# A change to a kernel

A Trainium2 kernel in raw Bass for eight cores. Each change is traced through the code before it is run; then its result is given, and at the end why.

## The inputs

From the reference program:

~~~python
kernel_name = 'mk_adj_preln_d2_adj_r2_28f679'
~~~

The reference program's inputs, by name, type and shape, before any split over the cores:

~~~text
x: float32 [3327, 512]
adj: float32 [3327, 3327]
L0_gnn_weight: float32 [512, 512]
L0_gnn_bias: float32 [512]
L1_gnn_rel_pair_index: int32 [10000, 2]
L1_gnn_Wq: float32 [512, 512]
L1_gnn_bq: float32 [512]
L1_gnn_Wk: float32 [512, 512]
L1_gnn_bk: float32 [512]
~~~

## The kernel

This version passes the check below. Parts that the changes do not touch are left out, as marked.

~~~python
from contextlib import ExitStack
import concourse.bass as bass
import concourse.mybir as mybir
import numpy as np
ALU = mybir.AluOpType
ACT = mybir.ActivationFunctionType
AX = mybir.AxisListType
F32 = mybir.dt.float32
F16 = mybir.dt.float16
BF16 = mybir.dt.bfloat16
I32 = mybir.dt.int32
U32 = mybir.dt.uint32
CORES = 8
P = 128
BANK = 512
N, D = 3327, 512
C = D // P
T = -(-N // P)
NP = T * P
R = -(-N // CORES)
BLOCKS = [(b, min(P, R - b)) for b in range(0, R, P)]
FIRST_ROWS = [min(c * R, N - R) for c in range(CORES)]
HEADS = 8
DK = D // HEADS
PAIRS = 10000
EPS = 1e-5
PARTS = 4
PART_ROWS = P // PARTS
PART_COLS = D // PARTS
assert BLOCKS[-1][1] == PART_ROWS
MASKED = 1e30
SELF_SCORE = 1e-7
GROUP = P
GROUPS = NP // GROUP
H_SCALE = 8.0
ADJ_SCALE = 256.0
G_SCALE = 0.5
W_SCALE = 64.0
def spans(sizes):
    firsts = [sum(sizes[:k]) for k in range(len(sizes))]
    return list(zip(firsts, sizes)), [k for k, n in enumerate(sizes) for _ in range(n)]
LOADS, LOAD_OF = spans([1] * 8 + [2] * 9)
STEPS, STEP_OF = spans([1] * 8 + [2] * 9)
LEAD = 3
COUNTS = {9: (0, 2), 10: (2, 2), 11: (4, 2), 13: (6, 2), 14: (8, 2)}
LATE_COUNTS = [(10, 9), (19, 7)]
CHUNKS = [*COUNTS.values(), *LATE_COUNTS]
RING = 8
H_RING = 4
WARM_UP = 16
W_LOAD = 11
W_STEP = 11
W_OPS = 2
assert (len(STEPS) - W_STEP) * W_OPS == 3 * C
assert all(sum(n for _, n in parts) == T for parts in (LOADS, STEPS, CHUNKS))
def gnn_kernel(nc, dram):
    with ExitStack() as ctx:
        own = {
            "x1": ctx.enter_context(nc.sbuf_tensor("x1_own", [P, len(BLOCKS), D], F32)),
            "h2": ctx.enter_context(nc.sbuf_tensor("h2_own", [P, len(BLOCKS), D], F32)),
            "x1_last": ctx.enter_context(nc.sbuf_tensor("x1_last", [P, PART_COLS], F32)),
            "h2_last": ctx.enter_context(nc.sbuf_tensor("h2_last", [P, PART_COLS], F32)),
            "rstd": ctx.enter_context(nc.sbuf_tensor("rstd_own", [P, len(BLOCKS)], F32)),
            "flag": ctx.enter_context(nc.sbuf_tensor("flag", [1, 1], I32)),
        }
        psum = ctx.enter_context(nc.psum_tensor("psum", [P, 8, BANK], F32))
        own["h2_acc"] = [psum[:, bank, :] for bank in (2, 3, C)]
        stored = [ctx.enter_context(nc.semaphore(f"stored{b}")) for b in range(len(BLOCKS))]
        flag_made = ctx.enter_context(nc.semaphore("flag_made"))
        unpacked = ctx.enter_context(nc.semaphore("unpacked"))
        h2_kept = ctx.enter_context(nc.semaphore("h2_kept"))
        engines = (nc.sync, nc.gpsimd, nc.scalar, nc.vector, nc.tensor)
        finish_rows = own_rows(nc, dram, own, psum, stored, flag_made, ctx)
        for engine in engines:
            engine.br("rows_end")
        with nc.body("general_path"):
            for engine in engines:
                for b in range(len(BLOCKS)):
                    engine.wait_ge(stored[b], 16)
            last = len(BLOCKS) - 1
            for b in range(last):
                nc.vector.tensor_scalar(own["h2"][:, b, :], own["h2_acc"][b], own["rstd"][:, b:b + 1], None, ALU.mult)
            ins = nc.vector.tensor_scalar(own["h2_last"][:], own["h2_last"][:], own["rstd"][:, last:], None, ALU.mult)
            ins.then_inc(h2_kept, 1)
            for engine in engines:
                engine.wait_ge(h2_kept, 1)
            for name in ("x1", "h2"):
                for q in range(PARTS):
                    nc.sync.dma_start(own[name][0:PART_ROWS, len(BLOCKS) - 1, q * PART_COLS:(q + 1) * PART_COLS],
                                      own[name + "_last"][q * PART_ROWS:(q + 1) * PART_ROWS, :]).then_inc(unpacked, 16)
            for engine in engines:
                engine.wait_ge(unpacked, 16 * 2 * PARTS)
            with ExitStack() as full:
                h2_all = full.enter_context(nc.sbuf_tensor("h2_all", [P, T, D], F32))
                kT = full.enter_context(nc.sbuf_tensor("kT", [P, C, NP], F32))
# ... lines 96 to 100 left out
        for engine in engines:
            engine.wait_ge(flag_made, 1)
        ones_found = nc.values_load(own["flag"][0:1, 0:1], min_val=0, max_val=2 * P * T * R,
                                     skip_runtime_bounds_check_because="it is a sum over elements of adj")
        for engine in engines:
            engine.br_cond(ones_found > 0, "general_path", "rows_done")
        nc.switch_bb("rows_done")
        for b in range(len(BLOCKS)):
            nc.sync.wait_ge(stored[b], 16)
def own_rows(nc, dram, own, psum, stored, flag_made, ctx):
    with ExitStack() as buffers:
        def sb(name, shape, dt):
            return buffers.enter_context(nc.sbuf_tensor(name, shape, dt))
        def sem(name):
            return ctx.enter_context(nc.semaphore(name))
        x1, h2, flag = own["x1"], own["h2"], own["flag"]
# ... lines 117 to 122 left out
        g_hi = sb("g_hi", [P, C, R], F16)
        g_lo = sb("g_lo", [P, C, R], F16)
        w_raw = sb("w_raw", [P, C, D], F32)
        w_hi = sb("w_hi", [P, C, D], F16)
        w_lo = sb("w_lo", [P, C, D], F16)
        bias = sb("bias", [P, D], F32)
        rows_out = sb("rows_out", [P, len(BLOCKS) - 1, D], F32)
        x1_last, h2_last = own["x1_last"], own["h2_last"]
        bias_last = sb("bias_last", [P, PART_COLS], F32)
        rows_last = sb("rows_last", [P, PART_COLS], F32)
        spread_last = sb("spread_last", [P, 6], F32)
        own_part = sb("own_part", [P, PARTS, 6], F32)
        spread_parts = sb("spread_parts", [P, PARTS + 1, 6], F32)
        same_row = sb("same_row", [P, P], F32)
        SETS = T + len(BLOCKS)
        bn6 = sb("bn6", [P, SETS, 2, 6], F32)
        mv = sb("mv", [P, SETS, 2], F32)
        turn = sb("turn", [P, T, 2], F32)
        rstd = sb("rstd", [P, T], F32)
        line = sb("line", [P, T, 2], F32)
        minus_mean = sb("minus_mean", [P, len(BLOCKS)], F32)
        rstd_own = own["rstd"]
        minus_half = sb("minus_half", [P, max(n for _, n in STEPS)], F32)
# ... lines 146 to 152 left out
        h32 = [psum[:, C + k, :] for k in range(H_RING)]
        flag_acc = psum[0:1, 0, 0:1]
        h2_acc = own["h2_acc"]
        LAST = len(BLOCKS) - 1
        ROW_ORDER = [0, 1, LAST, 2]
        PLACE = {b: k for k, b in enumerate(ROW_ORDER)}
        HALF_COLS = [slice(0, D // 2), slice(D // 2, D)]
        HALF_ROWS = [slice(0, R // 2), slice(R // 2, R)]
        last_product = psum[:, C + LAST, 0:PART_COLS]
        spread_acc = psum[:, 1, 0:(PARTS + 1) * 6]
        def part(q):
            return slice(q * PART_ROWS, (q + 1) * PART_ROWS), slice(q * PART_COLS, (q + 1) * PART_COLS)
        def product(b):
            return psum[:, C + b, :]
        x_in = [sem(f"x_in{g}") for g in range(len(LOADS))]
        adj_in = [sem(f"adj_in{g}") for g in range(len(LOADS))]
        w_in = sem("w_in")
        bias_in = sem("bias_in")
        last_in = sem("last_in")
        part_zeroed = sem("part_zeroed")
        own_part_made = sem("own_part_made")
# ... lines 174 to 179 left out
        var_done = sem("var_done")
        eps_zeroed = sem("eps_zeroed")
        eps_laid = sem("eps_laid")
        scale_laid = sem("scale_laid")
        mean_turned = sem("mean_turned")
        rstd_done = sem("rstd_done")
# ... lines 186 to 198 left out
        w_hi_made = sem("w_hi_made")
        w_lo_made = sem("w_lo_made")
        bias_added = sem("bias_added")
        product_done = sem("product_done")
        link = sem("dve_link")
        h2_made = sem("h2_made")
        rows_made = [sem(f"rows_made{b}") for b in range(len(BLOCKS))]
        act_counted = sem("act_counted")
        act_warm = sem("act_warm")
        last_done = sem("last_done")
        ones_summed = sem("ones_summed")
        ones_total = sem("ones_total")
        def load_first_x(engine, half):
            cols = HALF_COLS[half]
            engine.dma_start(x[:, 0, cols], dram["x_own"][:, 0, cols]).then_inc(x_in[0], 16)
        def load_first_adj(engine, half):
            cols = HALF_ROWS[half]
            engine.dma_start(adjT[:, 0, cols], dram["adjT_own"][:, 0, cols]).then_inc(adj_in[0], 16)
        def load_x(g):
            first, n = LOADS[g]
            nc.sync.dma_start(x[:, first:first + n, :], dram["x_own"][:, first:first + n, :]).then_inc(x_in[g], 16)
        def load_adj(g):
            first, n = LOADS[g]
            nc.sync.dma_start(adjT[:, first:first + n, :], dram["adjT_own"][:, first:first + n, :]
                              ).then_inc(adj_in[g], 16)
        def sync_loads(sp):
# ... lines 225 to 235 left out
            for q in range(PARTS):
                of, cols = part(q)
                sp.dma_start(x1_last[of, :], dram["x_own"][0:PART_ROWS, LAST, cols]).then_inc(last_in, 16)
                sp.dma_start(bias_last[of, :], dram["b0"].rearrange("(a d) -> a d", a=1)[:, cols].broadcast_to(
                    [PART_ROWS, PART_COLS])).then_inc(last_in, 16)
        def store_block(engine, b):
            first, rows = BLOCKS[b]
            engine.wait_ge(rows_made[b], 1)
            engine.dma_start(dram["out"][first:first + rows, :], rows_out[0:rows, b, :]).then_inc(stored[b], 16)
        def sync_stores(sp):
            store_block(sp, 0)
            first, rows = BLOCKS[-1]
            sp.wait_ge(rows_made[LAST], 1)
            sp.dma_start(dram["out"][first:first + rows, :].rearrange("r (q j) -> q r j", q=PARTS), rows_last[:]
                         ).then_inc(stored[LAST], 16)
            store_block(sp, 1)
        def scales(pool, s):
            t, n = STEPS[s]
            of = slice(t, t + n)
            pool.wait_ge(var_done, s + 1)
            nc.gpsimd.tensor_scalar(turn[:, of, 1], mv[:, of, 0], -H_SCALE, 1.0, ALU.mult, ALU.mult
                                    ).then_inc(mean_turned, 1)
            nc.gpsimd.tensor_tensor(rstd[:, of], mv[:, of, 1], minus_half[:, 0:n], ALU.pow).then_inc(rstd_done, 1)
            pool.wait_ge(mean_turned, s + 1)
            pool.wait_ge(rstd_done, s + 1)
            nc.gpsimd.tensor_tensor(line[:, of, :], turn[:, of, :],
                                    rstd[:, of].rearrange("p (n a) -> p n a", a=1).broadcast_to([P, n, 2]), ALU.mult
                                    ).then_inc(stat_done, 1)
        def row_scales(pool, b):
            pool.wait_ge(var_done, len(STEPS) + PLACE[b] + 1)
            if b < LAST:
                nc.gpsimd.tensor_scalar(minus_mean[:, b:b + 1], mv[:, T + b, 0:1], -1.0, 1.0, ALU.mult, ALU.mult
                                        ).then_inc(mean_turned, 1)
            nc.gpsimd.tensor_tensor(rstd_own[:, b:b + 1], mv[:, T + b, 1:2], minus_half[:, 0:1], ALU.pow
                                    ).then_inc(rstd_done, 1)
        def pool_tiles(pool):
            def split_weight(k, part):
                if part == 0:
                    pool.wait_ge(w_in, 16)
                    nc.gpsimd.tensor_scalar(w_raw[:, k, :], w_raw[:, k, :], W_SCALE, 1.0, ALU.mult, ALU.mult
                                            ).then_inc(w_scaled, 1)
                elif part == 1:
                    pool.wait_ge(w_scaled, k + 1)
                    nc.gpsimd.tensor_scalar(w_hi[:, k, :], w_raw[:, k, :], 1.0, 1.0, ALU.mult, ALU.mult
                                            ).then_inc(w_hi_made, 1)
                else:
                    pool.wait_ge(w_hi_made, k + 1)
                    nc.gpsimd.tensor_tensor(w_lo[:, k, :], w_raw[:, k, :], w_hi[:, k, :], ALU.subtract
                                            ).then_inc(w_lo_made, 1)
            nc.gpsimd.memset(minus_half[:], -0.5).then_inc(half_made, 1)
            nc.gpsimd.memset(same_row[:], 0.0).then_inc(same_row_made, 1)
            for k, d in enumerate(range(1 - PARTS, PARTS)):
                pool.wait_ge(same_row_made, k + 1)
                nc.gpsimd.affine_select(out=same_row[:], in_=same_row[:], compare_op=ALU.not_equal, fill=1.0,
                                        base=d * PART_ROWS, pattern=[[-1, P]], channel_multiplier=1
                                        ).then_inc(same_row_made, 1)
            nc.gpsimd.memset(turn[:, :, 0], H_SCALE).then_inc(scale_laid, 1)
            pool.wait_ge(half_made, 1)
            pool.wait_ge(scale_laid, 1)
            for s in range(len(STEPS)):
                scales(pool, s)
                for i in range((s - W_STEP) * W_OPS, (s - W_STEP + 1) * W_OPS):
                    if i >= 0:
                        split_weight(i // 3, i % 3)
            pool.wait_ge(bias_in, 16)
            for b in range(LAST):
                nc.gpsimd.tensor_tensor(x1[:, b, :], x[:, b, :], bias[:], ALU.add).then_inc(bias_added, 1)
            pool.wait_ge(last_in, 16 * 2 * PARTS)
            nc.gpsimd.tensor_tensor(x1_last[:], x1_last[:], bias_last[:], ALU.add).then_inc(bias_added, 1)
        def pool_rows(pool):
            for b in ROW_ORDER:
                row_scales(pool, b)
        act_counts = [0]
        def count_ones(act, chunk):
            first, n = chunk
            if act_counts[0] > 0:
                act.wait_ge(act_counted, act_counts[0])
            k = CHUNKS.index(chunk)
            nc.scalar.activation(sign[:, 0:n, :], adjT[:, first:first + n, :], ACT.Sign, bias=minus_limit[:],
                                 accum_out=ones_seen[:, k:k + 1]).then_inc(act_counted, 1)
            act_counts[0] += 1
        def act_tiles(act):
            def make_h(t):
                act.wait_ge(stat_done, STEP_OF[t] + 1)
                if t >= H_RING:
                    act.wait_ge(h_lo_made, STEP_OF[t - H_RING] + 1)
                nc.scalar.activation(h32[t % H_RING], x[:, t, :], ACT.Relu, bias=line[:, t, 1:2],
                                     scale=line[:, t, 0:1]).then_inc(h_made, 1)
            def ring_free(t, n):
                if t >= RING:
                    act.wait_ge(tile_used, STEP_OF[t + n - 1 - RING] + 1)
            def h_high(s):
                t, n = STEPS[s]
                ring_free(t, n)
                act.wait_ge(h_made, t + n - 1)
                bank, slot = C + t % H_RING, t % RING
                nc.scalar.activation(h_hi[:, slot:slot + n, :], psum[:, bank:bank + n, :], ACT.Copy
                                     ).then_inc(h_hi_made, 1)
            def adj_high(s):
                t, n = STEPS[s]
                ring_free(t, n)
                for g in range(LOAD_OF[t], LOAD_OF[t + n - 1] + 1):
                    act.wait_ge(adj_in[g], 16 if g > 0 else 16 * len(HALF_ROWS))
                slot = t % RING
                nc.scalar.activation(a_hi[:, slot:slot + n, :], adjT[:, t:t + n, :], ACT.Copy,
                                     scale=ADJ_SCALE).then_inc(a_hi_made, 1)
            load_first_x(act, 1)
            load_first_adj(act, 1)
            act.wait_ge(constants, 1)
            nc.scalar.activation(sign[:, 0, 0:1], ones[:], ACT.Copy)
            adj_high(0)
            act.wait_ge(stat_done, 1)
            nc.scalar.activation(h_hi[:, 0, :], x[:, 0, :], ACT.Relu, bias=line[:, 0, 1:2],
                                 scale=line[:, 0, 0:1]).then_inc(h_hi_made, 1)
# ... lines 350 to 356 left out
                    count_ones(act, COUNTS[s])
            count_ones(act, LATE_COUNTS[0])
            for c in range(C):
                act.wait_ge(g_done, c + 1)
                nc.scalar.activation(g_hi[:, c, :], g_acc[c], ACT.Copy,
                                     scale=G_SCALE / (ADJ_SCALE * H_SCALE)).then_inc(g_hi_made, 1)
        def act_rows(act):
            act.wait_ge(act_counted, len(CHUNKS) - 1)
            nc.scalar.activation(sign[:, 0, 0:1], ones[:], ACT.Copy).then_inc(act_warm, 1)
            act.wait_ge(act_warm, 1)
            for b in range(LAST):
                act.wait_ge(mean_turned, len(STEPS) + b + 1)
                nc.scalar.activation(h2_acc[b], x1[:, b, :], ACT.Relu, bias=minus_mean[:, b:b + 1]).then_inc(h2_made, 1)
                if b == 0:
                    count_ones(act, LATE_COUNTS[1])
            store_block(act, LAST - 1)
        def dve_tiles(dve):
            def x_spread(t):
                dve.wait_ge(x_in[LOAD_OF[t]], 16 if t > 0 else 16 * len(HALF_COLS))
                nc.vector.bn_stats(bn6[:, t, 0, :], x[:, t, :]).then_inc(spread_done, 1)
            def x_variances(s):
                first, n = STEPS[s]
                dve.wait_ge(spread_done, first + n)
                for k in range(first, first + n):
                    ins = nc.vector.bn_aggr(mv[:, k, :], bn6[:, k].rearrange("p a n -> p (a n)"))
                ins.then_inc(var_done, 1)
            def adj_low(s):
                t, n = STEPS[s]
                slot = t % RING
                dve.wait_ge(a_hi_made, s + 1)
                nc.vector.scalar_tensor_tensor(out=a_lo[:, slot:slot + n, :], in0=adjT[:, t:t + n, :],
                                               scalar=ADJ_SCALE, in1=a_hi[:, slot:slot + n, :], op0=ALU.mult,
                                               op1=ALU.subtract).then_inc(a_lo_made, 1)
            def first_h():
                dve.wait_ge(stat_done, 1)
                nc.vector.tensor_scalar(h32[0], x[:, 0, :], mv[:, 0, 0:1], line[:, 0, 0:1], ALU.subtract, ALU.mult
                                        ).then_inc(first_h_made, 1)
            def first_h_low():
                dve.wait_ge(h_hi_made, 1)
                dve.wait_ge(first_h_made, 1)
                nc.vector.scalar_tensor_tensor(out=h_lo[:, 0, :], in0=h32[0], scalar=0.0, in1=h_hi[:, 0, :],
                                               op0=ALU.max, op1=ALU.subtract).then_inc(h_lo_made, 1)
            def h_low(s):
                t, n = STEPS[s]
                bank, slot = C + t % H_RING, t % RING
                dve.wait_ge(h_hi_made, s + 1)
                dve.wait_ge(h_made, t + n - 1)
                nc.vector.tensor_tensor(h_lo[:, slot:slot + n, :], psum[:, bank:bank + n, :],
                                        h_hi[:, slot:slot + n, :], ALU.subtract).then_inc(h_lo_made, 1)
            nc.vector.memset(zeros[:], 0.0).then_inc(zeros_made, 1)
            nc.vector.memset(ones[:], 1.0)
            nc.vector.memset(minus_limit[:], 2.0 ** -24 - 1.0).then_inc(constants, 1)
            nc.vector.memset(bn6[:, :, 1, :], 0.0).then_inc(eps_zeroed, 1)
            nc.vector.memset(spread_parts[:, PARTS, :], 0.0).then_inc(eps_zeroed, 1)
            nc.vector.memset(own_part[:], 0.0).then_inc(part_zeroed, 1)
            dve.wait_ge(eps_zeroed, 2)
            nc.vector.memset(bn6[:, :, 1, 2], EPS * D)
            nc.vector.memset(spread_parts[:, PARTS, 2:3], EPS * D / PARTS).then_inc(eps_laid, 1)
            dve.wait_ge(part_zeroed, 1)
            for q in range(PARTS):
                ins = nc.vector.memset(own_part[part(q)[0], q, :], 1.0)
            ins.then_inc(own_part_made, 1)
            x_spread(0)
            dve.wait_ge(eps_laid, 1)
# ... lines 421 to 445 left out
        def dve_rows(dve):
            links = [0]
            def linked(ins):
                links[0] += 1
                ins.then_inc(link, 1)
                dve.wait_ge(link, links[0])
            def add_product(b):
                linked(nc.vector.scalar_tensor_tensor(out=x1[:, b, :], in0=product(b), scalar=1.0 / (G_SCALE * W_SCALE),
                                                      in1=x1[:, b, :], op0=ALU.mult, op1=ALU.add))
            def row_variances(b):
                dve.wait_ge(product_done, b + 1)
                add_product(b)
                linked(nc.vector.bn_stats(bn6[:, T + b, 0, :], x1[:, b, :]))
                nc.vector.bn_aggr(mv[:, T + b, :], bn6[:, T + b].rearrange("p a n -> p (a n)")).then_inc(var_done, 1)
            def add_rows(b):
                dve.wait_ge(h2_made, b + 1)
                dve.wait_ge(rstd_done, len(STEPS) + PLACE[b] + 1)
                nc.vector.scalar_tensor_tensor(out=rows_out[:, b, :], in0=h2_acc[b], scalar=rstd_own[:, b:b + 1],
                                               in1=x1[:, b, :], op0=ALU.mult, op1=ALU.add).then_inc(rows_made[b], 1)
            for c in range(C):
                dve.wait_ge(g_hi_made, c + 1)
                nc.vector.scalar_tensor_tensor(out=g_lo[:, c, :], in0=g_acc[c], scalar=G_SCALE / (ADJ_SCALE * H_SCALE),
                                               in1=g_hi[:, c, :], op0=ALU.mult,
                                               op1=ALU.subtract).then_inc(g_lo_made, 1)
            dve.wait_ge(bias_added, len(BLOCKS))
            row_variances(0)
            dve.wait_ge(last_done, 1)
            linked(nc.vector.scalar_tensor_tensor(out=x1_last[:], in0=last_product, scalar=1.0 / (G_SCALE * W_SCALE),
                                                  in1=x1_last[:], op0=ALU.mult, op1=ALU.add))
            linked(nc.vector.bn_stats(spread_last[:], x1_last[:]))
            dve.wait_ge(own_part_made, 1)
            nc.vector.tensor_tensor(spread_parts[:, 0:PARTS, :],
                                    spread_last[:].rearrange("p (a n) -> p a n", a=1).broadcast_to([P, PARTS, 6]),
                                    own_part[:], ALU.mult).then_inc(parts_spread, 1)
            add_rows(0)
            row_variances(1)
            dve.wait_ge(parts_joined, 1)
            nc.vector.bn_aggr(mv[:, T + LAST, :], spread_acc).then_inc(var_done, 1)
            dve.wait_ge(var_done, len(STEPS) + PLACE[LAST] + 1)
            linked(nc.vector.tensor_scalar(h2_last[:], x1_last[:], mv[:, T + LAST, 0:1], 0.0, ALU.subtract, ALU.max))
            row_variances(2)
            dve.wait_ge(act_counted, len(CHUNKS))
            nc.vector.tensor_reduce(ones_of_row[:], ones_seen[:], AX.X, ALU.add).then_inc(ones_summed, 1)
            dve.wait_ge(rstd_done, len(STEPS) + PLACE[LAST] + 1)
            nc.vector.scalar_tensor_tensor(out=rows_last[:], in0=h2_last[:], scalar=rstd_own[:, LAST:], in1=x1_last[:],
                                           op0=ALU.mult, op1=ALU.add).then_inc(rows_made[LAST], 1)
            add_rows(1)
            add_rows(2)
            dve.wait_ge(ones_total, 1)
            nc.vector.tensor_scalar(flag[0:1, 0:1], flag_acc, float(P * T * R), None, ALU.add).then_inc(flag_made, 1)
        def pe_products(pe):
            def times_high(t, c):
                hi = h_hi[:, t % RING, c * P:(c + 1) * P]
                nc.tensor.matmul(g_acc[c], hi, a_hi[:, t % RING, :], start=(t == 0), stop=False)
                nc.tensor.matmul(g_acc[c], hi, a_lo[:, t % RING, :], start=False, stop=False)
            def times_low(t, c):
                return nc.tensor.matmul(g_acc[c], h_lo[:, t % RING, c * P:(c + 1) * P], a_hi[:, t % RING, :],
                                        start=False, stop=(t == T - 1))
# ... lines 504 to 506 left out
            for s, (t, n) in enumerate(STEPS[:-1]):
# ... lines 508 to 513 left out
                for k in range(t, t + n):
                    for c in range(C):
                        mm = times_low(k, c)
                mm.then_inc(tile_used, 1)
            t, n = STEPS[-1]
            pe.wait_ge(h_hi_made, len(STEPS))
            pe.wait_ge(a_lo_made, len(STEPS))
            for c in range(C):
                for k in range(t, t + n):
                    times_high(k, c)
                if c == 0:
                    pe.wait_ge(h_lo_made, len(STEPS))
                for k in range(t, t + n):
                    mm = times_low(k, c)
                mm.then_inc(g_done, 1)
            pe.wait_ge(w_lo_made, C)
            def first_times_weight():
                of = slice(*BLOCKS[0])
                for k in range(C):
                    pe.wait_ge(g_hi_made, k + 1)
                    nc.tensor.matmul(product(0), g_hi[:, k, of], w_hi[:, k, :], start=(k == 0), stop=False)
                    nc.tensor.matmul(product(0), g_hi[:, k, of], w_lo[:, k, :], start=False, stop=False)
                    pe.wait_ge(g_lo_made, k + 1)
                    mm = nc.tensor.matmul(product(0), g_lo[:, k, of], w_hi[:, k, :], start=False, stop=(k == C - 1))
                mm.then_inc(product_done, 1)
            def high_times_weight(b):
                first, rows = BLOCKS[b]
                for k in range(C):
                    hi = g_hi[:, k, first:first + rows]
                    nc.tensor.matmul(product(b), hi, w_hi[:, k, :], start=(k == 0), stop=False)
                    nc.tensor.matmul(product(b), hi, w_lo[:, k, :], start=False, stop=False)
            def low_times_weight(b):
                first, rows = BLOCKS[b]
                for k in range(C):
                    mm = nc.tensor.matmul(product(b), g_lo[:, k, first:first + rows], w_hi[:, k, :], start=False,
                                          stop=(k == C - 1))
                mm.then_inc(product_done, 1)
            first_times_weight()
            first, rows = BLOCKS[LAST]
            for k in range(C):
                for g, w in ((g_hi, w_hi), (g_hi, w_lo), (g_lo, w_hi)):
                    for q in range(PARTS):
                        of, cols = part(q)
                        mm = nc.tensor.matmul(last_product[of, :], g[:, k, first:first + rows], w[:, k, cols],
                                              start=(k == 0 and w is w_hi and g is g_hi),
                                              stop=(k == C - 1 and g is g_lo))
            mm.then_inc(last_done, 1)
            high_times_weight(1)
            low_times_weight(1)
            pe.wait_ge(same_row_made, 2 * PARTS)
            pe.wait_ge(parts_spread, 1)
            nc.tensor.matmul(spread_acc, same_row[:], spread_parts[:].rearrange("p q n -> p (q n)"), start=True, stop=True
                             ).then_inc(parts_joined, 1)
            high_times_weight(2)
            low_times_weight(2)
            pe.wait_ge(constants, 1)
            pe.wait_ge(ones_summed, 1)
            nc.tensor.matmul(flag_acc, ones_of_row[:], ones[:], start=True, stop=True).then_inc(ones_total, 1)
        sync_loads(nc.sync)
        pool_tiles(nc.gpsimd)
        act_tiles(nc.scalar)
        dve_tiles(nc.vector)
        pe_products(nc.tensor)
        def finish_rows():
            sync_stores(nc.sync)
            pool_rows(nc.gpsimd)
            act_rows(nc.scalar)
            dve_rows(nc.vector)
        return finish_rows
def all_keys(nc, dram, psum, h2_all, kT):
    HALF = T // 2
    assert T % 2 == 0
    with ExitStack() as ctx:
        def sb(name, shape, dt):
            return ctx.enter_context(nc.sbuf_tensor(name, shape, dt))
        def sem(name):
            return ctx.enter_context(nc.semaphore(name))
# ... lines 591 to 596 left out
        bias = sb("all_bias", [P, D], F32)
# ... lines 598 to 601 left out
        mv = sb("all_mv", [P, 2], F32)
        var_eps = sb("all_var_eps", [P, 1], F32)
        minus_mean = sb("all_minus_mean", [P, 1], F32)
# ... lines 605 to 617 left out
        var_done = sem("all_var_done")
# ... lines 619 to 626 left out
        h2_made = sem("all_h2_made")
# ... lines 628 to 633 left out
        def _(sp):
# ... lines 635 to 637 left out
            sp.dma_start(bk[:], dram["bk"]).then_inc(inputs_in, 16)
            sp.dma_start(bias[:], dram["b0"].rearrange("(a d) -> a d", a=1).broadcast_to([P, D])).then_inc(inputs_in, 16)
            for j in range(GROUPS):
                for half in range(2):
                    if j + half > 0:
                        sp.wait_ge(half_used, 2 * j + half)
                    sp.dma_start(adjT[:], dram["adjT_all"][j, :, half * HALF:(half + 1) * HALF, :]).then_inc(half_in, 16)
                for t in range(j * GROUP // P, (j + 1) * GROUP // P):
                    if t > 0:
                        sp.wait_ge(h2_made, t)
                    sp.dma_start(row[:], dram["x_all"][:, t, :]).then_inc(row_in, 16)
        @block.gpsimd
        def _(pool):
# ... lines 651 to 656 left out
            def step(ins):
                steps[0] += 1
                ins.then_inc(pool_step, 1)
                pool.wait_ge(pool_step, steps[0])
            pool.wait_ge(ident_made, 1)
            for s in range(2 * T):
                pool.wait_ge(var_done, s + 1)
                nc.gpsimd.tensor_scalar(minus_mean[:], mv[:, 0:1], -1.0, 1.0, ALU.mult, ALU.mult)
                step(nc.gpsimd.tensor_scalar(var_eps[:], mv[:, 1:2], EPS, 1.0, ALU.add, ALU.mult))
                if s > 0:
                    if s <= T:
                        pool.wait_ge(h_made, s)
                    else:
                        pool.wait_ge(h2_made, s - T)
                step(nc.gpsimd.tensor_tensor(rstd[:], var_eps[:], minus_half[:], ALU.pow))
                nc.gpsimd.tensor_tensor(nmr[:], minus_mean[:], rstd[:], ALU.mult).then_inc(stat_done, 1)
        @block.scalar
        def _(act):
            for t in range(T):
                act.wait_ge(stat_done, t + 1)
                nc.scalar.activation(h[:, t, :], h[:, t, :], ACT.Relu, bias=nmr[:], scale=rstd[:]).then_inc(h_made, 1)
            for j in range(GROUPS):
                act.wait_ge(half_used, 2 * (j + 1))
                if j > 0:
                    act.wait_ge(row_done, j * GROUP // P)
                for c in range(C):
                    ins = nc.scalar.activation(gT[:, c, :], g_acc[c], ACT.Copy)
                ins.then_inc(g_kept, 1)
                for t in range(j * GROUP // P, (j + 1) * GROUP // P):
                    act.wait_ge(stat_done, T + t + 1)
                    nc.scalar.activation(h2_all[:, t, :], row[:], ACT.Relu, bias=nmr[:], scale=rstd[:]).then_inc(h2_made, 1)
                    act.wait_ge(h2_turned, t + 1)
                    if t > 0:
                        act.wait_ge(k_done, t)
                    nc.scalar.activation(h2T[:].rearrange("p c n -> p (c n)"), turned, ACT.Copy).then_inc(h2T_kept, 1)
        @block.vector
        def _(dve):
            def spreads(values, s):
                nc.vector.bn_stats(bn6[:], values).then_inc(spread, 1)
                dve.wait_ge(spread, s + 1)
                if s > 0:
                    dve.wait_ge(stat_done, s)
                nc.vector.bn_aggr(mv[:], bn6[:]).then_inc(var_done, 1)
                dve.wait_ge(var_done, s + 1)
            dve.wait_ge(x_in, 16)
            for t in range(T):
                spreads(h[:, t, :], t)
            dve.wait_ge(inputs_in, 16 * 4)
            for t in range(T):
                dve.wait_ge(row_in, 16 * (t + 1))
                nc.vector.tensor_tensor(row[:], row[:], bias[:], ALU.add).then_inc(x_added, 1)
                dve.wait_ge(x_added, t + 1)
                dve.wait_ge(row_done, t + 1)
                nc.vector.tensor_tensor(row[:], row_acc, row[:], ALU.add).then_inc(x1_made, 1)
                dve.wait_ge(x1_made, t + 1)
                spreads(row[:], T + t)
# ... lines 713 to 718 left out
        def _(pe):
# ... lines 720 to 722 left out
            for j in range(GROUPS):
                if j > 0:
                    pe.wait_ge(g_kept, j)
                for half in range(2):
                    pe.wait_ge(half_in, 16 * (2 * j + half + 1))
                    for c in range(C):
                        for n in range(HALF):
                            t = half * HALF + n
                            mm = nc.tensor.matmul(g_acc[c], h[:, t, c * P:(c + 1) * P], adjT[:, n, :], start=(t == 0),
                                                  stop=(t == T - 1))
                    mm.then_inc(half_used, 1)
                pe.wait_ge(g_kept, j + 1)
                for n in range(GROUP // P):
# ... lines 736 to 738 left out
                    for k in range(C):
                        mm = nc.tensor.matmul(row_acc, gT[:, k, n * P:(n + 1) * P], w0[:, k, :], start=(k == 0),
                                              stop=(k == C - 1))
                    mm.then_inc(row_done, 1)
                    pe.wait_ge(h2_made, t + 1)
                    if t > 0:
                        pe.wait_ge(h2T_kept, t)
                    for c in range(C):
                        mm = nc.tensor.transpose(turned[:, c * P:(c + 1) * P], h2_all[:, t, c * P:(c + 1) * P], ident[:])
                    mm.then_inc(h2_turned, 1)
                    pe.wait_ge(h2T_kept, t + 1)
                    if t > 0:
                        pe.wait_ge(k_kept, t)
                    for c in range(C):
                        for k in range(C):
                            mm = nc.tensor.matmul(k_acc[:, c * P:(c + 1) * P], wkT[:, k, c * P:(c + 1) * P], h2T[:, k, :],
                                                  start=(k == 0), stop=(k == C - 1))
                    mm.then_inc(k_done, 1)
def attention(nc, dram, own, psum, h2_all, kT, stored):
    ENTRY_ROWS = max(r for r in range(1, P + 1) if PAIRS % r == 0)
    ENTRY_COLS = PAIRS // ENTRY_ROWS
    COLS = [(c, min(BANK, NP - c)) for c in range(0, NP, BANK)]
    BATCHES = [(j, min(BANK // P, T - j)) for j in range(0, T, BANK // P)]
    assert R * N + PAIRS < 1 << 24
    with ExitStack() as ctx:
        def sb(name, shape, dt):
            return ctx.enter_context(nc.sbuf_tensor(name, shape, dt))
        def sem(name):
            return ctx.enter_context(nc.semaphore(name))
        x1, h2 = own["x1"], own["h2"]
# ... lines 769 to 787 left out
        listed_dram = nc.dram_tensor("listed_pairs", [R * N + PAIRS, 1], F32).ap()
        listed_rows = listed_dram[0:R * N, :].rearrange("(r c) a -> r (c a)", c=N)
        turned, q_acc, out_acc = psum[:, 0, :], psum[:, 1, :], psum[:, 4, :]
        def dots(head, k):
            return psum[:, 2 + (head * len(COLS) + k) % 2, :]
# ... lines 793 to 814 left out
        product_done = sem("att_product_done")
# ... lines 816 to 819 left out
        def _(sp):
# ... lines 821 to 829 left out
            for b, (first, rows) in enumerate(BLOCKS):
# ... lines 831 to 834 left out
                sp.wait_ge(result_made, b + 1)
                sp.wait_ge(stored[b], 16)
                sp.dma_start(dram["out"][first:first + rows, :], result[0:rows, :]).then_inc(result_stored, 16)
            sp.wait_ge(result_stored, 16 * len(BLOCKS))
# ... lines 839 to 858 left out
        @block.scalar
        def _(act):
            for b, (first, rows) in enumerate(BLOCKS):
                for head in range(HEADS):
                    act.wait_ge(top_made, b * HEADS + head + 1)
                    nc.scalar.activation(score[0:rows, :], score[0:rows, :], ACT.Exp, bias=minus_top[0:rows], scale=1.0,
                                         accum_out=total[0:rows]).then_inc(exp_done, 1)
        @block.vector
        def _(dve):
            links = [0]
            def linked(ins):
                links[0] += 1
                ins.then_inc(link, 1)
                dve.wait_ge(link, links[0])
            last = BLOCKS[-1][1]
            nc.vector.tensor_scalar(h2[0:last, len(BLOCKS) - 1, :], h2[0:last, len(BLOCKS) - 1, :], 0.0, None,
                                    ALU.max).then_inc(rectified, 1)
            nc.vector.memset(bias_of[:], 0.0)
            nc.vector.memset(scale_of[:], 0.0).then_inc(zeroed, 1)
# ... lines 878 to 992 left out
def build_program():
    nc = bass.Bass("TRN2", target_bir_lowering=False)
    shapes = {
        "x_own": ([P, T, D], F32), "adjT_own": ([P, T, R], F32), "w0": ([P, C, D], F32), "b0": ([D], F32),
        "x_all": ([P, T, D], F32), "adjT_all": ([GROUPS, P, T, GROUP], F32), "adj_own": ([R, N], F32),
        "own_nodes": ([P, len(BLOCKS) + 1], I32), "pairs": ([PAIRS, 2], I32), "wqT": ([P, C, D], F32),
        "bq": ([P, C], F32), "wkT": ([P, C, D], F32), "bk": ([P, C], F32),
    }
    dram = {n: nc.dram_tensor(n, s, dt, kind="ExternalInput").ap() for n, (s, dt) in shapes.items()}
    dram["out"] = nc.dram_tensor("out", [R, D], F32, kind="ExternalOutput").ap()
    gnn_kernel(nc, dram)
    return nc
def by_partition(a):
    return np.ascontiguousarray(a.reshape(-1, P, a.shape[1]).transpose(1, 0, 2))
# ... lines 1007 to 1022 left out
    for first in FIRST_ROWS:
# ... lines 1024 to 1033 left out
~~~

## The check

Each version is built for the chip and then run in the instruction-level simulator with its race detector on. The run must end, and the outputs must be finite and agree with the reference within bounds. A version can fail by a data race, a semaphore race, a deadlock, NaN or inf, wrong values, a read of memory that it has not written, or a refusal by the build. The simulator fills memory that was never written with NaN and refuses most reads of bytes that still belong to an earlier tile.

## Change 1, to the kernel above

~~~diff
--- before.py
+++ after.py
@@ -45,6 +45,7 @@
 COUNTS = {9: (0, 2), 10: (2, 2), 11: (4, 2), 13: (6, 2), 14: (8, 2)}
 LATE_COUNTS = [(10, 9), (19, 7)]
 CHUNKS = [*COUNTS.values(), *LATE_COUNTS]
+STORES = [1, 1, 2, 1]
 RING = 8
 H_RING = 4
 WARM_UP = 16
@@ -64,7 +65,7 @@
             "flag": ctx.enter_context(nc.sbuf_tensor("flag", [1, 1], I32)),
         }
         psum = ctx.enter_context(nc.psum_tensor("psum", [P, 8, BANK], F32))
-        own["h2_acc"] = [psum[:, bank, :] for bank in (2, 3, C)]
+        own["h2_acc"] = [own["h2"][:, 0, :], psum[:, 3, :], own["h2"][:, 2, :]]
         stored = [ctx.enter_context(nc.semaphore(f"stored{b}")) for b in range(len(BLOCKS))]
         flag_made = ctx.enter_context(nc.semaphore("flag_made"))
         unpacked = ctx.enter_context(nc.semaphore("unpacked"))
@@ -76,7 +77,7 @@
         with nc.body("general_path"):
             for engine in engines:
                 for b in range(len(BLOCKS)):
-                    engine.wait_ge(stored[b], 16)
+                    engine.wait_ge(stored[b], STORES[b] * 16)
             last = len(BLOCKS) - 1
             for b in range(last):
                 nc.vector.tensor_scalar(own["h2"][:, b, :], own["h2_acc"][b], own["rstd"][:, b:b + 1], None, ALU.mult)
@@ -106,7 +107,7 @@
             engine.br_cond(ones_found > 0, "general_path", "rows_done")
         nc.switch_bb("rows_done")
         for b in range(len(BLOCKS)):
-            nc.sync.wait_ge(stored[b], 16)
+            nc.sync.wait_ge(stored[b], STORES[b] * 16)
 def own_rows(nc, dram, own, psum, stored, flag_made, ctx):
     with ExitStack() as buffers:
         def sb(name, shape, dt):
@@ -136,6 +137,7 @@
         same_row = sb("same_row", [P, P], F32)
         SETS = T + len(BLOCKS)
         bn6 = sb("bn6", [P, SETS, 2, 6], F32)
+        bn6_halves = sb("bn6_halves", [P, 3, 6], F32)
         mv = sb("mv", [P, SETS, 2], F32)
         turn = sb("turn", [P, T, 2], F32)
         rstd = sb("rstd", [P, T], F32)
@@ -156,14 +158,18 @@
         LAST = len(BLOCKS) - 1
         ROW_ORDER = [0, 1, LAST, 2]
         PLACE = {b: k for k, b in enumerate(ROW_ORDER)}
+        H2_PLACE = PLACE
         HALF_COLS = [slice(0, D // 2), slice(D // 2, D)]
         HALF_ROWS = [slice(0, R // 2), slice(R // 2, R)]
         last_product = psum[:, C + LAST, 0:PART_COLS]
         spread_acc = psum[:, 1, 0:(PARTS + 1) * 6]
         def part(q):
             return slice(q * PART_ROWS, (q + 1) * PART_ROWS), slice(q * PART_COLS, (q + 1) * PART_COLS)
+        HALF_BANKS = [C + 2, 2]
         def product(b):
             return psum[:, C + b, :]
+        def half_product(half):
+            return psum[:, HALF_BANKS[half], 0:D // 2]
         x_in = [sem(f"x_in{g}") for g in range(len(LOADS))]
         adj_in = [sem(f"adj_in{g}") for g in range(len(LOADS))]
         w_in = sem("w_in")
@@ -202,6 +208,7 @@
         product_done = sem("product_done")
         link = sem("dve_link")
         h2_made = sem("h2_made")
+        rows_scaled = sem("rows_scaled")
         rows_made = [sem(f"rows_made{b}") for b in range(len(BLOCKS))]
         act_counted = sem("act_counted")
         act_warm = sem("act_warm")
@@ -242,13 +249,19 @@
             first, rows = BLOCKS[b]
             engine.wait_ge(rows_made[b], 1)
             engine.dma_start(dram["out"][first:first + rows, :], rows_out[0:rows, b, :]).then_inc(stored[b], 16)
+        def store_half(engine, half):
+            first, rows = BLOCKS[2]
+            cols = HALF_COLS[half]
+            engine.wait_ge(rows_made[2], half + 1)
+            engine.dma_start(dram["out"][first:first + rows, cols], rows_out[0:rows, 2, cols]).then_inc(stored[2], 16)
         def sync_stores(sp):
             store_block(sp, 0)
-            first, rows = BLOCKS[-1]
+            first, rows = BLOCKS[LAST]
             sp.wait_ge(rows_made[LAST], 1)
             sp.dma_start(dram["out"][first:first + rows, :].rearrange("r (q j) -> q r j", q=PARTS), rows_last[:]
                          ).then_inc(stored[LAST], 16)
             store_block(sp, 1)
+            store_half(sp, 1)
         def scales(pool, s):
             t, n = STEPS[s]
             of = slice(t, t + n)
@@ -263,9 +276,8 @@
                                     ).then_inc(stat_done, 1)
         def row_scales(pool, b):
             pool.wait_ge(var_done, len(STEPS) + PLACE[b] + 1)
-            if b < LAST:
-                nc.gpsimd.tensor_scalar(minus_mean[:, b:b + 1], mv[:, T + b, 0:1], -1.0, 1.0, ALU.mult, ALU.mult
-                                        ).then_inc(mean_turned, 1)
+            nc.gpsimd.tensor_scalar(minus_mean[:, b:b + 1], mv[:, T + b, 0:1], -1.0, 1.0, ALU.mult, ALU.mult
+                                    ).then_inc(mean_turned, 1)
             nc.gpsimd.tensor_tensor(rstd_own[:, b:b + 1], mv[:, T + b, 1:2], minus_half[:, 0:1], ALU.pow
                                     ).then_inc(rstd_done, 1)
         def pool_tiles(pool):
@@ -303,8 +315,20 @@
             pool.wait_ge(last_in, 16 * 2 * PARTS)
             nc.gpsimd.tensor_tensor(x1_last[:], x1_last[:], bias_last[:], ALU.add).then_inc(bias_added, 1)
         def pool_rows(pool):
-            for b in ROW_ORDER:
-                row_scales(pool, b)
+            row_scales(pool, 0)
+            pool.wait_ge(h2_made, H2_PLACE[0] + 1)
+            pool.wait_ge(rstd_done, len(STEPS) + PLACE[0] + 1)
+            nc.gpsimd.tensor_scalar(rows_out[:, 0, :], h2_acc[0], rstd_own[:, 0:1], None, ALU.mult).then_inc(rows_scaled, 1)
+            pool.wait_ge(rows_scaled, 1)
+            nc.gpsimd.tensor_tensor(rows_out[:, 0, :], rows_out[:, 0, :], x1[:, 0, :], ALU.add).then_inc(rows_made[0], 1)
+            row_scales(pool, 1)
+            row_scales(pool, LAST)
+            pool.wait_ge(h2_made, H2_PLACE[LAST] + 1)
+            pool.wait_ge(rstd_done, len(STEPS) + PLACE[LAST] + 1)
+            nc.gpsimd.tensor_scalar(rows_last[:], h2_last[:], rstd_own[:, LAST:], None, ALU.mult).then_inc(rows_scaled, 1)
+            pool.wait_ge(rows_scaled, 2)
+            nc.gpsimd.tensor_tensor(rows_last[:], rows_last[:], x1_last[:], ALU.add).then_inc(rows_made[LAST], 1)
+            row_scales(pool, 2)
         act_counts = [0]
         def count_ones(act, chunk):
             first, n = chunk
@@ -360,16 +384,20 @@
                 act.wait_ge(g_done, c + 1)
                 nc.scalar.activation(g_hi[:, c, :], g_acc[c], ACT.Copy,
                                      scale=G_SCALE / (ADJ_SCALE * H_SCALE)).then_inc(g_hi_made, 1)
+        def rectify(act, out, of, b):
+            act.wait_ge(mean_turned, len(STEPS) + PLACE[b] + 1)
+            nc.scalar.activation(out, of, ACT.Relu, bias=minus_mean[:, b:b + 1]).then_inc(h2_made, 1)
         def act_rows(act):
             act.wait_ge(act_counted, len(CHUNKS) - 1)
             nc.scalar.activation(sign[:, 0, 0:1], ones[:], ACT.Copy).then_inc(act_warm, 1)
             act.wait_ge(act_warm, 1)
-            for b in range(LAST):
-                act.wait_ge(mean_turned, len(STEPS) + b + 1)
-                nc.scalar.activation(h2_acc[b], x1[:, b, :], ACT.Relu, bias=minus_mean[:, b:b + 1]).then_inc(h2_made, 1)
-                if b == 0:
-                    count_ones(act, LATE_COUNTS[1])
-            store_block(act, LAST - 1)
+            rectify(act, h2_acc[0], x1[:, 0, :], 0)
+            count_ones(act, LATE_COUNTS[1])
+            rectify(act, h2_acc[1], x1[:, 1, :], 1)
+            rectify(act, h2_last[:], x1_last[:], LAST)
+            for cols in HALF_COLS:
+                rectify(act, h2_acc[2][:, cols], x1[:, 2, cols], 2)
+            store_half(act, 0)
         def dve_tiles(dve):
             def x_spread(t):
                 dve.wait_ge(x_in[LOAD_OF[t]], 16 if t > 0 else 16 * len(HALF_COLS))
@@ -408,9 +436,11 @@
             nc.vector.memset(minus_limit[:], 2.0 ** -24 - 1.0).then_inc(constants, 1)
             nc.vector.memset(bn6[:, :, 1, :], 0.0).then_inc(eps_zeroed, 1)
             nc.vector.memset(spread_parts[:, PARTS, :], 0.0).then_inc(eps_zeroed, 1)
+            nc.vector.memset(bn6_halves[:, 2, :], 0.0).then_inc(eps_zeroed, 1)
             nc.vector.memset(own_part[:], 0.0).then_inc(part_zeroed, 1)
-            dve.wait_ge(eps_zeroed, 2)
+            dve.wait_ge(eps_zeroed, 3)
             nc.vector.memset(bn6[:, :, 1, 2], EPS * D)
+            nc.vector.memset(bn6_halves[:, 2, 2:3], EPS * D)
             nc.vector.memset(spread_parts[:, PARTS, 2:3], EPS * D / PARTS).then_inc(eps_laid, 1)
             dve.wait_ge(part_zeroed, 1)
             for q in range(PARTS):
@@ -457,11 +487,12 @@
                 add_product(b)
                 linked(nc.vector.bn_stats(bn6[:, T + b, 0, :], x1[:, b, :]))
                 nc.vector.bn_aggr(mv[:, T + b, :], bn6[:, T + b].rearrange("p a n -> p (a n)")).then_inc(var_done, 1)
-            def add_rows(b):
-                dve.wait_ge(h2_made, b + 1)
+            def add_rows(b, cols, half):
+                dve.wait_ge(h2_made, H2_PLACE[b] + half + 1)
                 dve.wait_ge(rstd_done, len(STEPS) + PLACE[b] + 1)
-                nc.vector.scalar_tensor_tensor(out=rows_out[:, b, :], in0=h2_acc[b], scalar=rstd_own[:, b:b + 1],
-                                               in1=x1[:, b, :], op0=ALU.mult, op1=ALU.add).then_inc(rows_made[b], 1)
+                nc.vector.scalar_tensor_tensor(out=rows_out[:, b, cols], in0=h2_acc[b][:, cols],
+                                               scalar=rstd_own[:, b:b + 1], in1=x1[:, b, cols], op0=ALU.mult,
+                                               op1=ALU.add).then_inc(rows_made[b], 1)
             for c in range(C):
                 dve.wait_ge(g_hi_made, c + 1)
                 nc.vector.scalar_tensor_tensor(out=g_lo[:, c, :], in0=g_acc[c], scalar=G_SCALE / (ADJ_SCALE * H_SCALE),
@@ -477,20 +508,21 @@
             nc.vector.tensor_tensor(spread_parts[:, 0:PARTS, :],
                                     spread_last[:].rearrange("p (a n) -> p a n", a=1).broadcast_to([P, PARTS, 6]),
                                     own_part[:], ALU.mult).then_inc(parts_spread, 1)
-            add_rows(0)
             row_variances(1)
             dve.wait_ge(parts_joined, 1)
             nc.vector.bn_aggr(mv[:, T + LAST, :], spread_acc).then_inc(var_done, 1)
-            dve.wait_ge(var_done, len(STEPS) + PLACE[LAST] + 1)
-            linked(nc.vector.tensor_scalar(h2_last[:], x1_last[:], mv[:, T + LAST, 0:1], 0.0, ALU.subtract, ALU.max))
-            row_variances(2)
+            for half, cols in enumerate(HALF_COLS):
+                dve.wait_ge(product_done, 2 + half + 1)
+                linked(nc.vector.scalar_tensor_tensor(out=x1[:, 2, cols], in0=half_product(half),
+                                                      scalar=1.0 / (G_SCALE * W_SCALE), in1=x1[:, 2, cols],
+                                                      op0=ALU.mult, op1=ALU.add))
+                linked(nc.vector.bn_stats(bn6_halves[:, half, :], x1[:, 2, cols]))
+            nc.vector.bn_aggr(mv[:, T + 2, :], bn6_halves[:].rearrange("p a n -> p (a n)")).then_inc(var_done, 1)
             dve.wait_ge(act_counted, len(CHUNKS))
             nc.vector.tensor_reduce(ones_of_row[:], ones_seen[:], AX.X, ALU.add).then_inc(ones_summed, 1)
-            dve.wait_ge(rstd_done, len(STEPS) + PLACE[LAST] + 1)
-            nc.vector.scalar_tensor_tensor(out=rows_last[:], in0=h2_last[:], scalar=rstd_own[:, LAST:], in1=x1_last[:],
-                                           op0=ALU.mult, op1=ALU.add).then_inc(rows_made[LAST], 1)
-            add_rows(1)
-            add_rows(2)
+            add_rows(1, slice(0, D), 0)
+            for half, cols in enumerate(HALF_COLS):
+                add_rows(2, cols, half)
             dve.wait_ge(ones_total, 1)
             nc.vector.tensor_scalar(flag[0:1, 0:1], flag_acc, float(P * T * R), None, ALU.add).then_inc(flag_made, 1)
         def pe_products(pe):
@@ -548,6 +580,15 @@
                     mm = nc.tensor.matmul(product(b), g_lo[:, k, first:first + rows], w_hi[:, k, :], start=False,
                                           stop=(k == C - 1))
                 mm.then_inc(product_done, 1)
+            def half_times_weight(half):
+                first, rows = BLOCKS[2]
+                of, cols = slice(first, first + rows), HALF_COLS[half]
+                for k in range(C):
+                    nc.tensor.matmul(half_product(half), g_hi[:, k, of], w_hi[:, k, cols], start=(k == 0), stop=False)
+                    nc.tensor.matmul(half_product(half), g_hi[:, k, of], w_lo[:, k, cols], start=False, stop=False)
+                    mm = nc.tensor.matmul(half_product(half), g_lo[:, k, of], w_hi[:, k, cols], start=False,
+                                          stop=(k == C - 1))
+                mm.then_inc(product_done, 1)
             first_times_weight()
             first, rows = BLOCKS[LAST]
             for k in range(C):
@@ -564,8 +605,8 @@
             pe.wait_ge(parts_spread, 1)
             nc.tensor.matmul(spread_acc, same_row[:], spread_parts[:].rearrange("p q n -> p (q n)"), start=True, stop=True
                              ).then_inc(parts_joined, 1)
-            high_times_weight(2)
-            low_times_weight(2)
+            for half in range(len(HALF_COLS)):
+                half_times_weight(half)
             pe.wait_ge(constants, 1)
             pe.wait_ge(ones_summed, 1)
             nc.tensor.matmul(flag_acc, ones_of_row[:], ones[:], start=True, stop=True).then_inc(ones_total, 1)
~~~

### Trace

1. The diff, hunk by hunk.
 - `STORES = [1, 1, 2, 1]` is new and multiplies 16 in the `stored[b]` waits of `general_path` and `rows_done`.
 - `h2_acc` becomes SBUF `h2[:, 0]`, PSUM bank 3 and SBUF `h2[:, 2]`.
 - `bn6_halves` [P, 3, 6] is new, with two more memsets and `eps_zeroed` waited at 3.
 - `HALF_BANKS = [6, 2]`, `half_product`, `H2_PLACE` and semaphore `rows_scaled` are new.
 - Block 2 is stored in halves, half 1 by SP and half 0 by ACT.
 - `row_scales` now turns the mean for LAST too.
 - Pool makes `rows_out[:, 0]` and `rows_last`. ACT makes `h2_last` and block 2 in halves.
 - DVE loses `add_rows(0)`, the `h2_last` line and the `rows_last` line. It handles block 2 in halves.
 - PE replaces the block 2 product by `half_times_weight`.

2. Constants. R = 416, so BLOCKS is (0,128), (128,128), (256,128), (384,32). LAST = 3, C = 4, T = 26 and len(STEPS) = 17. PLACE is {0:0, 1:1, 3:2, 2:3}.

3. `var_done` after the tiles stands at 17. DVE then runs `row_variances(0)` (18), `row_variances(1)` (19), the `spread_acc` aggregation (20) and the `bn6_halves` aggregation (21). Pool waits 17 + PLACE + 1: 18 for block 0, 19 for 1, 20 for 3, 21 for 2. The order matches `pool_rows`: 0, 1, LAST, 2.

4. `mean_turned` gets one increment per `row_scales`, now including LAST: 18, 19, 20, 21. `rectify` waits 17 + PLACE[b] + 1, so 18, 19, 20 and 21 twice. Had LAST still skipped its increment, ACT would wait for ever at LAST's `rectify`. The dropped `if b < LAST` supplies it. `minus_mean` has len(BLOCKS) = 4 columns, so column 3 exists.

5. `h2_made` on ACT goes block 0 (1), block 1 (2), LAST (3), then block 2's halves (4, 5). Pool waits 1 and 3. DVE `add_rows(1, ..., 0)` waits 1 + 0 + 1 = 2. `add_rows(2)` waits 3 + 0 + 1 = 4 and 3 + 1 + 1 = 5. All agree.

6. `product_done` gets block 0 (1), block 1 (2), half 0 (3), half 1 (4). DVE waits `2 + half + 1`, which is 3 and 4.

7. Is bank 6 or bank 2 still in use when the half products start? Bank 6 was an `h32` slot. Its readers on DVE end with `h_lo_made`, and PE waited `h_lo_made` for all 17 steps; the ACT reads end with `h_hi_made`, also waited at 17. Bank 2 is taken to be `g_acc[2]` (its definition is left out). It is read by ACT up to `g_hi_made` 3 and by DVE up to `g_lo_made` 3. `first_times_weight` waits both at 4 before it ends. The old user of bank 2 after that, `h2_acc[0]`, is now in SBUF. Each half is one group alone in its bank with `start=(k == 0)`, so no other group's bits are cleared (the Trainium skill, PSUM page: the zero region is the whole bank).

8. Two engines in one bank at once? While PE writes bank 6 and then 2, DVE may read bank 5 (`product(1)`), bank 1 (`spread_acc`), then bank 6 after `product_done` 3, when PE is in bank 2. ACT writes bank 3 for block 1 only; DVE reads it after `h2_made` 2. Bank 3's earlier uses as `g_acc[3]` precede `product_done` and thus `mean_turned` 19. The flag matmul in bank 0 stands behind `ones_summed`. No overlap appears.

9. Pool may not touch PSUM. Its new operands are `h2_acc[0]` (now `own["h2"]`), `rstd_own`, `rows_out`, `x1`, `h2_last`, `x1_last` and `rows_last`, all SBUF. `tensor_scalar` with a [P, 1] pointer and `None` is a form this file otherwise uses only on DVE; the printed Pool calls pass a second scalar. The same ISA operation with one op is not forbidden by any stated rule, though the Trainium skill does not say it is accepted on Pool. This stays a small build risk.

10. Pool to Pool reads need a wait or an explicit drain. `rstd_own[:, 0:1]` is read after `rstd_done` 18 and column LAST after 20. `rows_out[:, 0]` is reread after `rows_scaled` 1 and `rows_last` after 2. `x1[:, 0]` came from DVE under a `linked` wait before `var_done` 18; `x1_last` likewise before 20.

11. Statistics of block 2. Each half's `bn_stats` covers 256 columns into slots 0 and 1. Slot 2 is zeros with element 2 at `EPS * D`. Total count is 512, so the variance gains EPS * 512 / 512 = EPS, as `bn6` does in its second set. A zero-count set last is the layout `bn6` already feeds it. Who orders the memsets? `eps_zeroed` has three increments and is waited at 3. The `bn6_halves` value memset sits before the memset that raises `eps_laid`, which DVE waits. Both `bn_stats` are linked before the aggregation.

12. The removed DVE line computed max(x1_last - mean, 0). ACT now gives Relu(x1_last + minus_mean[:, 3]), the same value. `mv[:, T + LAST]` holds each partition's own row statistics through `same_row`, and `minus_mean` is turned on all 128 partitions, so the packed layout is right.

13. Stores. `rows_made[2]` gets 1 then 2 from DVE. ACT waits 1 for columns 0:256; SP waits 2 for 256:512. DVE writing half 1 while ACT's DMA reads half 0 touches other bytes. `stored[2]` reaches 32 from two queues, and waits in both endings ask for 32. `stored[0]`, `[1]` and `[3]` reach 16, which STORES matches.

14. Does `sp.wait_ge(stored[b], 16)` in `attention` become a semaphore race for b = 2? Either DMA alone could reach 16 there, but every engine passed `engine.wait_ge(stored[b], STORES[b] * 16)` on entering `general_path`, so both increments are already behind it.

15. General path data. `h2[:, 0]` and `h2[:, 2]` are scaled in place by DVE, block 1 comes from bank 3, and `h2_last` is scaled in place. Pool's read of `h2[:, 0]` and `h2_last` precedes `rows_made` and `stored`. ACT's writes precede the same. Nothing is scaled twice earlier, since `rows_out` is a separate buffer.

16. Deadlock walk. DVE reaches `parts_spread` without needing Pool's rows. PE joins the parts, then runs both halves needing nothing more. Pool waits `h2_made` 1, given by ACT after `mean_turned` 18, which Pool already issued. Pool waits `h2_made` 3: ACT needs `mean_turned` 19 and 20, both issued before that wait. ACT's `count_ones` needs only its own `act_counted`. DVE's wait for `act_counted` 7 closes there, then `ones_summed` frees PE. `add_rows(2)` needs `rstd_done` 21, and Pool gets there after `rows_last`. SP waits `rows_made` 0, LAST, 1, 2, none of which depends on SP. No cycle.

17. DVE `add_rows(2)` has two SBUF tensors starting at partition 0, one quadrant. `add_rows(1)` and the half products have one PSUM tensor each. The SBUF growth is 72 bytes per partition. Left-out lines hold `g_acc`'s definition and some tile loops; the diff does not alter them.

18. Weighing. Every count, bank handover and read has a closing line. The riskiest new access is PE's write of bank 2 for half 1, closed by `pe.wait_ge(g_lo_made, k + 1)` at k = 3 and the matching `g_hi_made` wait. The remaining doubt is Pool's one-op `tensor_scalar` form. The forecast is that the version passes.

Verdict before the run: it passes the check (chance of passing: 87 in 100).

### Result

The version passed the check.

## Why change 1 passed

A near version failed with a data race:

~~~text
PsumBankConflict: PSUM bank conflict (core 0): DVE READ(psum) and the earlier Activation WRITE(psum) both use PSUM bank 4, partitions 0-31, and nothing orders them: the earlier instruction is Activation instruction #79 and engine DVE is only synchronized with Activation instructions through #78.
Prior Instruction I-8488 : ACT Activation out=[dt.float32@psum_set+2304:[[4096, 128], [1, 256]]] in=[dt.float32@x1_own_set+1280:[[2048, 128], [1, 256]], dt.float32@minus_mean_set+2:[[4, 128], [1, 1]], 1, 0] func=ActivationFunctionType.Relu  update:S[h2_made]++1
[cut]
~~~

From that version to this one:

~~~diff
--- before.py
+++ after.py
@@ -66,5 +66,5 @@
         }
         psum = ctx.enter_context(nc.psum_tensor("psum", [P, 8, BANK], F32))
-        own["h2_acc"] = [own["h2"][:, 0, :], psum[:, 3, :], psum[:, C, :]]
+        own["h2_acc"] = [own["h2"][:, 0, :], psum[:, 3, :], own["h2"][:, 2, :]]
         stored = [ctx.enter_context(nc.semaphore(f"stored{b}")) for b in range(len(BLOCKS))]
         flag_made = ctx.enter_context(nc.semaphore("flag_made"))
~~~

The easiest place to break is block 2 in halves. ACT makes both halves with `rectify(act, h2_acc[2][:, cols], x1[:, 2, cols], 2)`, raising `h2_made` to 4 and then 5. DVE's `add_rows(2, cols, half)` waits `H2_PLACE[b] + half + 1`, so it reads half 0 at count 4, while ACT may still be writing half 1.

The columns are disjoint, which is enough only in SBUF. For PSUM the message states the rule: two engines on one bank and the same partitions must be ordered. The Trainium skill's PSUM page agrees that disjoint columns of one bank × quadrant still collide.

The near version put this block in `psum[:, C, :]`, bank 4. Its message names the ACT write at `psum_set+2304`, which is 4 * 512 + 256: half 1, reading `x1_own_set+1280`, which is 2 * 512 + 256. DVE was synchronized through #78, and the write is #79. The DVE reader is cut off, but in the printed code, with block 2 in bank 4, the DVE read of that bank that waits only for half 0's write is `add_rows` of half 0, at `h2_made` 4; half 1 waits for 5.

In this version `own["h2"][:, 2, :]` takes the block out of PSUM, so only the data order matters, and each half has its own count. Block 1 stays in bank 3 safely: one ACT write, then DVE's reads after `h2_made` 2.

On a chip. No chip run of this version is shown, and a pass in the simulator leaves that open.

The trace in hindsight. The forecast rested on the counts, chiefly step 5 (`h2_made` 4 and 5 for the halves), with step 8 for the banks. Neither asks what would happen if the halves shared a PSUM bank, and step 18 ranks PE's write of bank 2 as the riskiest access, so the deciding risk was closed only by implication, in step 8's remark that ACT writes bank 3 for block 1 only. Step 1 records the move of `h2_acc[2]` to SBUF but no step says why it matters. The result settles step 9's doubt as far as the build and simulator go: the Pool `tensor_scalar` with `None` is accepted. Step 7 took the bank of `g_acc[2]` from a left-out definition; the pass agrees with it.

To carry over. When a buffer's write and its read on another engine are split into column halves with a count per half, check whether the buffer is in PSUM: there the reader of the first half must also be ordered against the write of the second half in the same bank, while in SBUF disjoint columns suffice.
